# Two group-normalised Fourier convolution layers added to the input, eight batches

A Trainium2 kernel in raw Bass, and a series of changes to it. Each change is traced through the code, then its result is given.

For each of eight batches the tensor engine takes 16 channel pairs through row and column DFTs, and the scalar engine squares the input and copies results from PSUM to SBUF. The vector and gpsimd engines compute the statistics and the weighted sums over spectra, layer 0's in quads of four pairs; `prod_v`, `prod_g`, `tacc` and the PSUM bank `mid` are reused from stage to stage and from batch to batch. Steps 1 to 9 of the next batch finish both layers of the batch before it, and from step 10 a second pass transforms the sum back and adds it to a fresh load of `x` in `x2`. Every engine runs `body(1)` and a loop from 2 to `B`, and every engine but sync, which has its own code for batch 0, also a first `body(0)` and a last `body(B)`. Ordering between engines is by hand-counted semaphores, most of whose targets are expressions of the batch number.

## The kernel

This version passes the check below.

~~~python
import math
import numpy as np
import concourse.bass as bass
from concourse import mybir
from contextlib import ExitStack
FP32 = mybir.dt.float32
BF16 = mybir.dt.bfloat16
ALU = mybir.AluOpType
ACT = mybir.ActivationFunctionType
AX = mybir.AxisListType
B, C, H, W = 8, 32, 512, 512
K0 = 32
K1 = 12
M1 = 2 * K1
P = 128
NJ = H // P
NW = W // P
NP = C // 2
NQ = 4
PQ = NP // NQ
HO = C // 2
GROUP = 2 * H * W
EPS = 1e-5
MATS = ["rc", "rs", "rcn", "dc", "ah", "ahr0", "ahi0", "rc1", "rs1", "rcn1", "s1", "s1r0", "s1i0",
        "qc", "qs", "qsn", "pc", "ps", "psn", "ident"]
MAT_AT = {name: n * P for n, name in enumerate(MATS)}
SUMS = ["ones", "sums", "w8", "w4", "ysum"]
SUM_AT = {name: len(MATS) * P + n for n, name in enumerate(SUMS)}
ROW_DFT = len(MATS) * P + 8
COL_DFT = ROW_DFT + NJ * 2 * K0
ROW_INV = COL_DFT + NW * 2 * K0
COL_INV = ROW_INV + H
NCONST = COL_INV + W
def constants():
    t = np.zeros((P, NCONST), np.float64)
    def z(i, cs, k):
        return 64 * i + 32 * cs + k
    def g(o, i, k):
        return 64 * o + 32 * i + k
    def put(name, row, col, v):
        t[row, MAT_AT[name] + col] += v
    for i in range(2):
        for o in range(2):
            for k in range(K0):
                put("rc", z(i, 0, k), g(o, i, k), 1)
                put("rcn", z(i, 0, k), g(o, i, k), -1)
                put("rs", z(i, 1, k), g(o, i, k), -1)
            for i2 in range(2):
                put("dc", z(i2, 0, 0), g(o, i, 0), -0.5)
            for m in range(M1):
                j, sign = (m, -1) if m < K1 else (M1 - m, 1)
                put("rc1", z(i, 0, j), g(o, i, m), 1)
                put("rcn1", z(i, 0, j), g(o, i, m), -1)
                put("rs1", z(i, 1, j), g(o, i, m), sign)
    for o in range(2):
        for i in range(2):
            for rep in range(2):
                for k in range(K0):
                    put("ah", g(o, i, k), g(rep, o, k), 0.5)
                    put("ahr0", g(o, i, k), g(rep, o, k), 0.25 if k else 0.5)
                    put("ahi0", g(o, i, k), g(rep, o, k), 0.25 if k else 0)
                for m in range(K1):
                    put("s1", g(o, i, m), g(rep, o, m), 1)
                for m in range(1, K1):
                    put("s1r0", g(o, i, m), g(rep, o, m), 0.5)
                    put("s1i0", g(o, i, m), g(rep, o, m), 0.5)
                for m in range(K1, M1):
                    put("s1r0", g(o, i, M1 - m), g(rep, o, m), 0.5)
                    put("s1i0", g(o, i, M1 - m), g(rep, o, m), -0.5)
                for i2 in range(2):
                    put("s1r0", g(o, i, 0), g(rep, i2, 0), 0.5 if i2 == o else -0.5)
            for k in range(K0):
                put("qc", g(o, i, k), k, 1)
                put("qs", g(o, i, k), 64 + k, 1)
                put("qsn", g(o, i, k), 64 + k, -1)
            for m in range(M1):
                r = m if m < K1 else K0 + m - K1
                put("pc", g(o, i, m), r, 1)
                put("ps", g(o, i, m), 64 + r, 1)
                put("psn", g(o, i, m), 64 + r, -1)
    t[:, SUM_AT["ones"]] = 1
    t[:, MAT_AT["ident"]:MAT_AT["ident"] + P] = np.eye(P)
    for i in range(2):
        t[z(i, 0, 0), SUM_AT["sums"]] = 1
        t[g(0, i, 0), SUM_AT["w4"]] = -4
        t[g(0, i, 0), SUM_AT["ysum"]] = 2
    t[0:64, SUM_AT["w8"]] = 8
    def angle(a, b, n):
        return 2 * np.pi * np.mod(np.multiply.outer(a, b), n) / n
    part, kx = np.arange(P), np.arange(K0)
    for j in range(NJ):
        a = angle(NJ * part + j, kx, H)
        t[:, ROW_DFT + 64 * j:ROW_DFT + 64 * j + 64] = np.concatenate([np.cos(a), np.sin(a)], 1)
        a = angle(P * j + part, kx, W)
        t[:, COL_DFT + 64 * j:COL_DFT + 64 * j + 64] = np.concatenate([np.cos(a), np.sin(a)], 1)
        rows = np.concatenate([kx, np.arange(H - K1, H)])
        a = angle(rows, NJ * part + j, H)
        t[0:K0 + K1, ROW_INV + P * j:ROW_INV + P * j + P] = np.cos(a)
        t[64:64 + K0 + K1, ROW_INV + P * j:ROW_INV + P * j + P] = np.sin(a)
    gain = np.where(kx == 0, 1.0, 2.0)[:, None] / (H * W)
    a = angle(kx, np.arange(W), W)
    for i in range(2):
        t[64 * i:64 * i + 32, COL_INV:COL_INV + W] = gain * np.cos(a)
        t[64 * i + 32:64 * i + 64, COL_INV:COL_INV + W] = -gain * np.sin(a)
    return t.astype(np.float32)
STEPS = NP
QUAD_STEP = [7, 10, 13]
QUAD_CHUNKS = [[2, 1, 1], [2, 1, 1], [2, 1, 1]]
LAST_QUAD_STEP, CROSS_STEP, CC_STEP, L1_STEP, PV_STEP = 1, 3, 4, 5, 9
PASS2 = {10: 3, 11: 3, 12: 3, 13: 3, 14: 2, 15: 2}
assert sum(PASS2.values()) == NP
NO4 = 4
NO2 = 2
NY = 4
U1 = HO // NO2
def conv_preact_two_layers(nc, x, coeff_re, coeff_im, proj, w1_re, w1_im, w2_re, w2_im, table, out):
    xv = x.rearrange("b c (p j) w -> b c p (j w)", j=NJ)
    ov = out.rearrange("b c (p j) w -> b c p (j w)", j=NJ)
    ctx = ExitStack()
    with ctx:
        def sb(name, shape, dt=FP32):
            return ctx.enter_context(nc.sbuf_tensor(name, shape, dt))
        def sem(name):
            return ctx.enter_context(nc.semaphore(name))
        def view(t, offset, dims, parts=P, part0=0):
            row = t[:].ap[0][0]
            return bass.AP(tensor=t[:].tensor, offset=part0 * row + offset, ap=[[row, parts], *dims])
        const = sb("const", [P, NCONST])
        w0 = sb("w0", [P, HO, NQ, K0, 2, PQ])
        w1 = sb("w1", [P, HO, 2, NP, K1])
        x1 = sb("x1", [P, 4, NJ * W])
        x2 = sb("x2", [P, 4, NJ * W])
        rows = sb("rows", [P, W])
        cols = sb("cols", [P, NW, P])
        zq = sb("zq", [P, 2 * PQ, 2, K0])
        xt = sb("xt", [P, 2, NP, K0])
        xb = sb("xb", [P, 2, NP, K1])
        junk = sb("junk", [P, 2, 1024], BF16)
        sq = sb("sq", [P, NP, 4])
        prod_v = sb("prod_v", [P, 1024])
        prod_g = sb("prod_g", [P, 2, 1024])
        tacc = sb("tacc", [P, 2, HO, K0])
        tq = sb("tq", [P, 2, 2, NO4, K0])
        xab = sb("xab", [P, 2, K0, 2, PQ])
        xab1 = sb("xab1", [P, 2, 2, NP, K1])
        vacc = sb("vacc", [P, 2, HO, K1])
        csb = sb("csb", [P, NP, 2, 2, K0])
        gsb = sb("gsb", [P, 2, H])
        st = sb("st", [P, 5, PQ])
        var0 = sb("var0", [P, NP])
        rr0 = sb("rr0", [P, 2, PQ])
        st1 = sb("st1", [P, 4, NP])
        rr1 = sb("rr1", [P, 2, NP])
        dq = sb("dq", [P, 2, NP])
        expo = sb("expo", [P, NP])
        ah = csb[:, 0:8, :, :, :].rearrange("p a i r k -> p (a i r k)").rearrange("p (r n) -> p r n", r=2)
        def bank(name):
            return ctx.enter_context(nc.psum_tensor(name, [P, 512], FP32))
        fa = bank("fa")
        ft = bank("ft")
        zb = bank("zb")
        mid = bank("mid")
        yb = [bank(f"y{n}") for n in range(NY)]
        def mat(name):
            return const[:, MAT_AT[name]:MAT_AT[name] + P]
        def total(name):
            return const[:, SUM_AT[name]:SUM_AT[name] + 1].broadcast_to([P, P])
        def half(name, o):
            return const[64 * o:64 * o + 64, MAT_AT[name]:MAT_AT[name] + P]
        row_dft = const[:, ROW_DFT:COL_DFT].rearrange("p (j n) -> p j n", j=NJ)
        col_dft = const[:, COL_DFT:ROW_INV].rearrange("p (j n) -> p j n", j=NW)
        row_inv = const[:, ROW_INV:COL_INV]
        col_inv = const[:, COL_INV:NCONST]
        coef = [x2[:, n, :].rearrange("p (r n) -> p r n", r=2) for n in (0, 1)]
        wst = [x2[:, n, :].rearrange("p (i q k s c) -> p i q k s c", i=2, q=NQ, k=K0, s=2) for n in (2, 3)]
        projb = prod_g[:, 0, 0:P]
        s_const = sem("s_const")
        s_zero = sem("s_zero")
        s_proj = sem("s_proj")
        s_w1 = sem("s_w1")
        s_coef = [sem("s_coef0"), sem("s_coef1")]
        s_wc = sem("s_wc")
        s_wst = sem("s_wst")
        s_w0 = [sem("s_w0a"), sem("s_w0b")]
        s_x1 = [sem(f"s_x1_{n}") for n in range(4)]
        s_x2 = [sem(f"s_x2_{n}") for n in range(4)]
        s_out = [sem(f"s_out_{n}") for n in range(4)]
        s_fa = sem("s_fa")
        s_sq = sem("s_sq")
        s_junk = sem("s_junk")
        s_rows = sem("s_rows")
        s_ft = sem("s_ft")
        s_cols = sem("s_cols")
        s_zb = sem("s_zb")
        s_zq = sem("s_zq")
        s_quad = sem("s_quad")
        s_keep = sem("s_keep")
        s_st = sem("s_st")
        s_rs = sem("s_rs")
        s_rr = sem("s_rr")
        s_xab = sem("s_xab")
        s_pv0 = sem("s_pv0")
        s_pg0 = sem("s_pg0")
        s_red = sem("s_red")
        s_tacc = sem("s_tacc")
        s_cross = sem("s_cross")
        s_ah = sem("s_ah")
        s_cadd = sem("s_cadd")
        s_cmul = sem("s_cmul")
        s_cred = sem("s_cred")
        s_tot = sem("s_tot")
        s_st1 = sem("s_st1")
        s_rs1 = sem("s_rs1")
        s_rr1 = sem("s_rr1")
        s_cc = sem("s_cc")
        s_ccc = sem("s_ccc")
        s_l1 = sem("s_l1")
        s_x1s = sem("s_x1s")
        s_xab1 = sem("s_xab1")
        s_pv1 = sem("s_pv1")
        s_pg1 = sem("s_pg1")
        s_red1 = sem("s_red1")
        s_pv = sem("s_pv")
        s_cs = sem("s_cs")
        s_gp = sem("s_gp")
        s_gs = sem("s_gs")
        s_y = sem("s_y")
        s_add = sem("s_add")
        block = ctx.enter_context(nc.Block())
        def is_zero(b):
            return isinstance(b, int) and b == 0
        def pass2_pairs(s):
            first = sum(n for step, n in PASS2.items() if step < s)
            return range(first, first + PASS2.get(s, 0))
        def quad_chunks(s):
            for q, start in enumerate(QUAD_STEP):
                done = 0
                for n, count in enumerate(QUAD_CHUNKS[q]):
                    for t in range(done, done + count):
                        if s == start + n:
                            yield q, t
                    done += count
        @block.sync
        def _(sp):
            def load_pass1(b, s):
                if s >= 2 or not is_zero(b):
                    sp.wait_ge(s_fa, b * NP + s - 1)
                    sp.wait_ge(s_sq, b * NP + s - 1)
                for m in (2 * s, 2 * s + 1):
                    sp.dma_start(x1[:, m % 4, :], xv[b, m]).then_inc(s_x1[m % 4], 16)
            def load_pass2(a, k):
                for m in (2 * k, 2 * k + 1):
                    n = m % 4
                    if m >= 4 or not is_zero(a):
                        sp.wait_ge(s_out[n], a * 128 + 16 * (m // 4))
                    sp.dma_start(x2[:, n, :], xv[a, m]).then_inc(s_x2[n], 16)
            sp.dma_start(const[:, :], table).then_inc(s_const, 16)
            def load_coef(k):
                n = k % 2
                if k >= 2:
                    sp.wait_ge(s_wc, 4 * (k - 1))
                for r, src in enumerate((coeff_re, coeff_im)):
                    for kg in range(4):
                        sp.dma_start(coef[n][32 * kg:32 * kg + 32, r, :],
                                     src[:, 8 * kg + k].rearrange("r j c -> r (j c)")).then_inc(s_coef[n], 16)
            def scatter_w0(k):
                sp.wait_ge(s_wst, 8 * (k + 1))
                for kg in range(4):
                    for o in range(2):
                        for i in range(2):
                            part = 64 * o + 32 * i + 8 * kg + k
                            src = wst[k % 2][32 * kg + o:32 * kg + 32:2, i].rearrange("p q k s c -> p (q k s c)")
                            dst = w0[part:part + 1].rearrange("p o q k s c -> p o (q k s c)")
                            sp.dma_start(dst, src).then_inc(s_w0[k % 2], 16)
            def body(b):
                for s in range(STEPS):
                    load_pass1(b, s)
                    for k in pass2_pairs(s):
                        load_pass2(b - 1, k)
            load_pass1(0, 0)
            load_coef(0)
            load_coef(1)
            for s in range(STEPS):
                if s + 1 < STEPS:
                    load_pass1(0, s + 1)
                if s < 8:
                    scatter_w0(s)
                    if s + 2 < 8:
                        load_coef(s + 2)
            sp.wait_ge(s_w0[0], 64 * 16)
            sp.wait_ge(s_w0[1], 64 * 16)
            body(1)
            with sp.Fori(2, B) as b:
                body(b)
            for k in range(NP):
                load_pass2(B - 1, k)
        @block.tensor
        def _(pe):
            def wc_products(k):
                pe.wait_ge(s_coef[k % 2], 8 * 16 * (k // 2 + 1))
                for r in range(2):
                    for hh in range(2):
                        u = 4 * k + 2 * r + hh
                        if u >= NY:
                            pe.wait_ge(s_wst, 2 * (u - NY + 1))
                        nc.tensor.matmul(yb[u % NY][:, :], projb, coef[k % 2][:, r, 512 * hh:512 * hh + 512],
                                         start=True, stop=True).then_inc(s_wc, 1)
            def transposes(b, s):
                pe.wait_ge(s_rows, b * NP + s + 1)
                if s or not is_zero(b):
                    pe.wait_ge(s_cols, b * NP + s)
                for w in range(NW):
                    last = nc.tensor.transpose(ft[:, P * w:P * w + P], rows[:, P * w:P * w + P], mat("ident"))
                last.then_inc(s_ft, 1)
            def row_transform(b, s):
                if s or not is_zero(b):
                    pe.wait_ge(s_rows, b * NP + s)
                for i in range(2):
                    m = 2 * s + i
                    pe.wait_ge(s_x1[m % 4], b * 128 + 16 * (m // 4 + 1))
                for j in range(NJ):
                    for i in range(2):
                        slot = (2 * s + i) % 4
                        last = nc.tensor.matmul(fa[64 * i:64 * i + 64, :], row_dft[:, j, :],
                                                x1[:, slot, W * j:W * j + W],
                                                start=(j == 0), stop=(j == NJ - 1))
                last.then_inc(s_fa, 1)
            def col_transform(b, s):
                pe.wait_ge(s_cols, b * NP + s + 1)
                if s or not is_zero(b):
                    pe.wait_ge(s_zq, b * NP + s)
                for w in range(NW):
                    last = nc.tensor.matmul(zb[:, 0:2 * K0], cols[:, w, :], col_dft[:, w, :],
                                            start=(w == 0), stop=(w == NW - 1))
                last.then_inc(s_zb, 1)
            def quad_spectra(b, q):
                pe.wait_ge(s_zq, b * NP + PQ * (q + 1))
                pe.wait_ge(s_sq, b * NP + PQ * (q + 1))
                if q:
                    pe.wait_ge(s_keep, 2 * (NQ * b + q))
                    pe.wait_ge(s_xab, 2 * (NQ * b + q))
                z = zq[:, PQ * (q % 2):PQ * (q % 2) + PQ]
                nc.tensor.matmul(mid[:, 0:16], total("ones"), sq[:, PQ * q:PQ * q + PQ, :], start=True, stop=True)
                nc.tensor.matmul(mid[:, 16:20], total("sums"), z[:, :, 0, 0], start=True, stop=True)
                for at, n, c, sn, cn in ((128, K0, "rc", "rs", "rcn"), (384, K1, "rc1", "rs1", "rcn1")):
                    re = mid[:, at:at + PQ * n]
                    im = mid[:, at + PQ * n:at + 2 * PQ * n]
                    nc.tensor.matmul(re, mat(c), z[:, :, 0, 0:n], start=True, stop=False)
                    nc.tensor.matmul(re, mat(sn), z[:, :, 1, 0:n], start=False, stop=False)
                    nc.tensor.matmul(re.rearrange("p (a k) -> p a k", k=n)[:, :, 0], mat("dc"), z[:, :, 0, 0],
                                     start=False, stop=True)
                    nc.tensor.matmul(im, mat(sn), z[:, :, 0, 0:n], start=True, stop=False)
                    last = nc.tensor.matmul(im, mat(cn), z[:, :, 1, 0:n], start=False, stop=True)
                last.then_inc(s_quad, 1)
            def cross_spectra(a):
                pe.wait_ge(s_keep, 2 * NQ * (a + 1))
                pe.wait_ge(s_xab, 2 * NQ * (a + 1))
                pe.wait_ge(s_red, 32 * (a + 1))
                pe.wait_ge(s_tacc, 12 * (a + 1))
                for r, col0 in enumerate(("ahr0", "ahi0")):
                    if r:
                        pe.wait_ge(s_ah, 2 * a + 1)
                        pe.wait_ge(s_cadd, 2 * a + 1)
                    m3 = mid[:, :].rearrange("p (a k) -> p a k", k=K0)
                    nc.tensor.matmul(m3[:, :, 1:K0], mat("ah"), tacc[:, r, :, 1:K0], start=True, stop=True)
                    nc.tensor.matmul(m3[:, :, 0], mat(col0), tacc[:, r, :, 0], start=True, stop=True)\
                        .then_inc(s_cross, 1)
            def cross_totals(a):
                pe.wait_ge(s_cred, 2 * (a + 1))
                pe.wait_ge(s_ah, 2 * (a + 1))
                nc.tensor.matmul(mid[:, 0:NP], total("w8"), dq[:, 0, :], start=True, stop=False)
                nc.tensor.matmul(mid[:, 0:NP], total("w8"), dq[:, 1, :], start=False, stop=False)
                p0 = prod_v[:, 0:512].rearrange("p (a k) -> p a k", k=K0)
                nc.tensor.matmul(mid[:, 0:NP], total("w4"), p0[:, :, 0], start=False, stop=True)
                a0 = ah[:, 0, :].rearrange("p (a k) -> p a k", k=K0)
                nc.tensor.matmul(mid[:, NP:2 * NP], total("ysum"), a0[:, :, 0], start=True, stop=True)\
                    .then_inc(s_tot, 1)
            def inverse_input_l0(a):
                for u in range(4):
                    o, r = u // 2, u % 2
                    if u == 0:
                        pe.wait_ge(s_st1, 5 * a + 2)
                    else:
                        pe.wait_ge(s_ccc, 4 * a + u)
                    k = slice(64 * o, 64 * o + 64)
                    nc.tensor.matmul(mid[:, :], half("qc", o), tacc[k, r], start=True, stop=False)
                    nc.tensor.matmul(mid[:, :], half("qs" if r else "qsn", o), tacc[k, 1 - r],
                                     start=False, stop=True).then_inc(s_cc, 1)
            def layer1_input(a):
                pe.wait_ge(s_ccc, 4 * (a + 1))
                for r, col0 in enumerate(("s1r0", "s1i0")):
                    m3 = mid[:, 192 * r:192 * r + 192].rearrange("p (a k) -> p a k", k=K1)
                    nc.tensor.matmul(m3[:, :, 1:K1], mat("s1"), tacc[:, r, :, 1:K1], start=True, stop=True)
                    last = nc.tensor.matmul(m3[:, :, 0], mat(col0), tacc[:, r, :, 0], start=True, stop=True)
                last.then_inc(s_l1, 1)
            def inverse_input_l1(a, after):
                pe.wait_ge(s_red1, 2 * U1 * (a + 1))
                for sem_, count in after:
                    pe.wait_ge(sem_, count)
                for u in range(4):
                    o, r = u // 2, u % 2
                    if u:
                        pe.wait_ge(s_cs, 4 * a + u)
                    k = slice(64 * o, 64 * o + 64)
                    nc.tensor.matmul(mid[:, 0:192], half("pc", o), vacc[k, r], start=True, stop=False)
                    nc.tensor.matmul(mid[:, 0:192], half("ps" if r else "psn", o), vacc[k, 1 - r],
                                     start=False, stop=True).then_inc(s_pv, 1)
            def inverse_rows(a, k, ft_uses):
                if k == 0:
                    pe.wait_ge(s_cs, 4 * (a + 1))
                if k or not is_zero(a):
                    pe.wait_ge(s_gs, a * NP + k)
                pe.wait_ge(s_cols, ft_uses)
                nc.tensor.matmul(ft[:, :], csb[:, k].rearrange("p i r k -> p (i r k)"), row_inv,
                                 start=True, stop=True).then_inc(s_gp, 1)
            def inverse_cols(a, k):
                pe.wait_ge(s_gs, a * NP + k + 1)
                for j in range(NJ):
                    for i in range(2):
                        u = 8 * k + 2 * j + i
                        pe.wait_ge(s_add, a * 128 + max(u - NY + 1, 0))
                        nc.tensor.matmul(yb[u % NY][:, :], gsb[64 * i:64 * i + 64, k % 2, P * j:P * j + P],
                                         col_inv[64 * i:64 * i + 64, :], start=True, stop=True).then_inc(s_y, 1)
            def gp_uses(a, pairs_done):
                if pairs_done or not is_zero(a):
                    pe.wait_ge(s_gs, a * NP + pairs_done)
            def body(b, first, last):
                a = b - 1
                done = 0
                for s in range(STEPS):
                    if s or not first:
                        if not (last and s):
                            if not first:
                                gp_uses(a, done)
                            transposes(b, s - 1)
                    if not last:
                        row_transform(b, s)
                    if s or not first:
                        if not (last and s):
                            col_transform(b, s - 1)
                    if first and s < 8:
                        if s == 0:
                            pe.wait_ge(s_proj, 4 * 16)
                        wc_products(s)
                    if not first:
                        if s == LAST_QUAD_STEP:
                            quad_spectra(a, NQ - 1)
                        if s == CROSS_STEP:
                            cross_spectra(a)
                        if s == CC_STEP:
                            cross_totals(a)
                            inverse_input_l0(a)
                        if s == L1_STEP:
                            layer1_input(a)
                        if s == PV_STEP:
                            nq = NQ * b + 1 if not last else NQ * b
                            inverse_input_l1(a, [(s_keep, 2 * nq), (s_xab, 2 * nq)])
                    if not last and s in QUAD_STEP:
                        q = QUAD_STEP.index(s)
                        if q == 0 and not first:
                            pe.wait_ge(s_x1s, a + 1)
                        if q == 1 and not first:
                            pe.wait_ge(s_cs, 4 * (a + 1))
                        quad_spectra(b, q)
                    if not first:
                        for k in pass2_pairs(s):
                            uses = b * NP + s if not last else b * NP
                            inverse_rows(a, k, uses)
                            inverse_cols(a, k)
                            done = k + 1
            pe.wait_ge(s_const, 16)
            body(0, True, False)
            body(1, False, False)
            with pe.Fori(2, B) as b:
                body(b, False, False)
            body(B, False, True)
        @block.scalar
        def _(act):
            def copy(dst, src):
                return nc.scalar.activation(dst, src, ACT.Copy)
            def squares(b, s):
                for i in range(2):
                    m = 2 * s + i
                    act.wait_ge(s_x1[m % 4], b * 128 + 16 * (m // 4 + 1))
                    if i == 0 and not is_zero(b):
                        act.wait_ge(s_quad, NQ * (b - 1) + s // PQ + 1)
                    for hh in range(2):
                        if i or hh == 0:
                            act.wait_ge(s_junk, 3 * NP * b + 3 * s + 2 * i + hh - (1 if i else 0))
                        else:
                            act.wait_ge(s_sq, NP * b + s)
                        last = nc.scalar.activation(junk[:, hh, :], x1[:, m % 4, 1024 * hh:1024 * hh + 1024], ACT.Square,
                                                    accum_out=sq[:, s, 2 * i + hh:2 * i + hh + 1])
                        if i == 0 or hh == 0:
                            last.then_inc(s_junk, 1)
                last.then_inc(s_sq, 1)
            def copy_rows(b, s):
                act.wait_ge(s_fa, b * NP + s + 1)
                if s or not is_zero(b):
                    act.wait_ge(s_ft, b * NP + s)
                copy(rows[:, :], fa[:, :]).then_inc(s_rows, 1)
            def copy_cols(b, s):
                act.wait_ge(s_ft, b * NP + s + 1)
                if s or not is_zero(b):
                    act.wait_ge(s_zb, b * NP + s)
                copy(cols[:, :, :].rearrange("p a b -> p (a b)"), ft[:, :]).then_inc(s_cols, 1)
            def copy_spectrum(b, s):
                act.wait_ge(s_zb, b * NP + s + 1)
                if s >= 8 or not is_zero(b):
                    act.wait_ge(s_quad, NQ * b + (s - 8) // PQ + 1)
                copy(zq[:, s % (2 * PQ)].rearrange("p t k -> p (t k)"), zb[:, 0:2 * K0]).then_inc(s_zq, 1)
            def keep_quad(b, q):
                act.wait_ge(s_quad, NQ * b + q + 1)
                if q == 0 and not is_zero(b):
                    act.wait_ge(s_xab1, 2 * b)
                for dst, at, n in ((xt, 128, K0), (xb, 384, K1)):
                    copy(dst[:, :, PQ * q:PQ * q + PQ, :],
                         mid[:, at:at + 2 * PQ * n].rearrange("p (r a k) -> p r a k", r=2, k=n)).then_inc(s_keep, 1)
            def copy_cross(a):
                act.wait_ge(s_gp, NP * a)
                for r in range(2):
                    act.wait_ge(s_cross, 2 * a + r + 1)
                    copy(ah[:, r, :], mid[:, :]).then_inc(s_ah, 1)
            def copy_inverse_input(a):
                for u in range(4):
                    o, r = u // 2, u % 2
                    act.wait_ge(s_cc, 4 * a + u + 1)
                    copy(csb[:, :, o, r, :], mid[:, :].rearrange("p (a k) -> p a k", k=K0)).then_inc(s_ccc, 1)
            def copy_inverse_rows(a, k):
                act.wait_ge(s_gp, a * NP + k + 1)
                act.wait_ge(s_y, a * 128 + 8 * max(k - 1, 0))
                copy(gsb[:, k % 2, :], ft[:, :]).then_inc(s_gs, 1)
            def store(a, k):
                for i in range(2):
                    m = 2 * k + i
                    act.wait_ge(s_add, a * 128 + 8 * (k + 1) - 1 + i)
                    act.dma_start(ov[a, m], x2[:, m % 4, :]).then_inc(s_out[m % 4], 16)
            def body(b, first, last):
                a = b - 1
                for s in range(STEPS):
                    if (s or not first) and not (last and s):
                        copy_cols(b, s - 1)
                    if not last:
                        squares(b, s)
                        copy_rows(b, s)
                    if (s or not first) and not (last and s):
                        copy_spectrum(b, s - 1)
                    if not first:
                        if s == LAST_QUAD_STEP:
                            keep_quad(a, NQ - 1)
                        if s == CROSS_STEP:
                            copy_cross(a)
                        if s == CC_STEP:
                            copy_inverse_input(a)
                    if not last and s in QUAD_STEP:
                        keep_quad(b, QUAD_STEP.index(s))
                    if not first:
                        for k in pass2_pairs(s):
                            copy_inverse_rows(a, k)
                            if k:
                                store(a, k - 1)
                if not first:
                    store(a, NP - 1)
            act.wait_ge(s_zero, 2)
            for kg in range(4):
                act.dma_start(prod_g[32 * kg:32 * kg + 32, 0, 32 * kg:32 * kg + 32],
                              proj.rearrange("o r -> r o"), allow_slow_non_contiguous=True).then_inc(s_proj, 16)
            for n, (src, slot) in enumerate(((w1_re, 0), (w1_im, 1), (w2_re, 0), (w2_im, 1))):
                for o in range(2):
                    for i in range(2):
                        part = 64 * o + 32 * i + K1 * (n // 2)
                        for ho in range(HO):
                            act.dma_start(w1[part:part + K1, ho, slot], src[i::2, 2 * ho + o].rearrange("c x y -> x c y"),
                                          allow_slow_non_contiguous=True).then_inc(s_w1, 16)
            body(0, True, False)
            body(1, False, False)
            with act.Fori(2, B) as b:
                body(b, False, False)
            body(B, False, True)
            for n in range(4):
                act.wait_ge(s_out[n], 16 * B * C // 4)
        @block.vector
        def _(dve):
            def to_staging(k):
                if k >= 2:
                    dve.wait_ge(s_w0[k % 2], 16 * 16 * (k // 2))
                for r in range(2):
                    for hh in range(2):
                        u = 4 * k + 2 * r + hh
                        dve.wait_ge(s_wc, u + 1)
                        for i in range(2):
                            src = yb[u % NY][:, :].rearrange("p (k q c i) -> p i q k c", q=NQ, c=PQ, i=2)[:, i]
                            dst = wst[k % 2][:, i, :, 16 * hh:16 * hh + 16, r, :]
                            nc.vector.tensor_copy(dst, src).then_inc(s_wst, 1)
            def quad_statistics(b, q):
                n = NQ * b + q
                dve.wait_ge(s_keep, 2 * (n + 1))
                nc.vector.tensor_reduce(st[:, 0, :], mid[:, 0:16].rearrange("p (a n) -> p a n", n=4), AX.X, ALU.add)\
                    .then_inc(s_st, 1)
                nc.vector.tensor_scalar(st[:, 1, :], mid[:, 16:20], 1.0 / GROUP, None, ALU.mult).then_inc(s_st, 1)
                dve.wait_ge(s_st, 5 * n + 2)
                nc.vector.tensor_tensor(st[:, 2, :], st[:, 1, :], st[:, 1, :], ALU.mult).then_inc(s_st, 1)
                dve.wait_ge(s_st, 5 * n + 3)
                v = var0[:, PQ * q:PQ * q + PQ]
                nc.vector.scalar_tensor_tensor(v, st[:, 0, :], 1.0 / GROUP, st[:, 2, :], ALU.mult, ALU.subtract)\
                    .then_inc(s_st, 1)
                dve.wait_ge(s_st, 5 * n + 4)
                nc.vector.tensor_scalar(st[:, 3, :], v, 0.0, EPS, ALU.max, ALU.add).then_inc(s_st, 1)
                dve.wait_ge(s_rs, n + 1)
                nc.vector.tensor_scalar(rr0[:, 0, :], rr0[:, 1, :], -1.0, None, ALU.mult).then_inc(s_rr, 1)
                if q or not is_zero(b):
                    dve.wait_ge(s_pg0, 4 * n)
                    dve.wait_ge(s_pv0, 4 * n)
                dve.wait_ge(s_rr, n + 1)
                nc.vector.tensor_tensor(view(xab, 0, [[260, 2], [1, PQ], [8, K0]]),
                                        view(mid, 128, [[0, 2], [K0, PQ], [1, K0]]),
                                        view(rr0, PQ, [[0, 2], [1, PQ], [0, K0]]), ALU.mult).then_inc(s_xab, 1)
                nc.vector.tensor_tensor(view(xab, 4, [[252, 2], [1, PQ], [8, K0]]),
                                        view(mid, 256, [[0, 2], [K0, PQ], [1, K0]]),
                                        view(rr0, 0, [[PQ, 2], [1, PQ], [0, K0]]), ALU.mult).then_inc(s_xab, 1)
            def mix_chunk(b, q, t):
                n = 4 * (NQ * b + q) + t
                if q:
                    dst = tq[:, t % 2]
                    if q > 1 or t > 1:
                        dve.wait_ge(s_tacc, 12 * b + 4 * (q - 1) + t - 1)
                    elif not is_zero(b):
                        dve.wait_ge(s_tacc, 12 * b)
                else:
                    dst = tacc[:, :, NO4 * t:NO4 * t + NO4, :]
                    if not is_zero(b) and t == 0:
                        dve.wait_ge(s_l1, b)
                        dve.wait_ge(s_cc, 4 * b)
                dve.wait_ge(s_xab, 2 * (NQ * b + q + 1))
                if q or t:
                    dve.wait_ge(s_red, 2 * n - 1)
                elif not is_zero(b):
                    dve.wait_ge(s_red1, 2 * U1 * b)
                pr = prod_v[:, :].rearrange("p (o n) -> p o n", o=NO4)
                nc.vector.tensor_tensor(pr, w0[:, NO4 * t:NO4 * t + NO4, q].rearrange("p o k s c -> p o (k s c)"),
                                        view(xab, 0, [[0, NO4], [1, 256]]), ALU.mult).then_inc(s_pv0, 1)
                dve.wait_ge(s_pv0, n + 1)
                nc.vector.tensor_reduce(dst[:, 0], prod_v[:, :].rearrange("p (o k n) -> p o k n", o=NO4, k=K0),
                                        AX.X, ALU.add).then_inc(s_red, 1)
                dve.wait_ge(s_pg0, n + 1)
                nc.vector.tensor_reduce(dst[:, 1],
                                        prod_g[:, t % 2, :].rearrange("p (o k n) -> p o k n", o=NO4, k=K0),
                                        AX.X, ALU.add).then_inc(s_red, 1)
            def cross_terms(a):
                dve.wait_ge(s_keep, 2 * NQ * (a + 1))
                dve.wait_ge(s_red, 8 * NQ * (a + 1))
                for r in range(2):
                    c = prod_v[:, 512 * r:512 * r + 512]
                    dve.wait_ge(s_ah, 2 * a + r + 1)
                    nc.vector.tensor_tensor(c, mid[:, :], xt[:, r].rearrange("p a k -> p (a k)"), ALU.add)\
                        .then_inc(s_cadd, 1)
                    dve.wait_ge(s_cadd, 2 * a + r + 1)
                    nc.vector.tensor_tensor(c, c, ah[:, r, :], ALU.mult).then_inc(s_cmul, 1)
                    dve.wait_ge(s_cmul, 2 * a + r + 1)
                    nc.vector.tensor_reduce(dq[:, r, :], c.rearrange("p (a k) -> p a k", k=K0), AX.X, ALU.add)\
                        .then_inc(s_cred, 1)
            def layer1_statistics(a):
                dve.wait_ge(s_tot, a + 1)
                nc.vector.scalar_tensor_tensor(st1[:, 0, :], mid[:, 0:NP], 1.0 / (GROUP * H * W), var0[:, :],
                                               ALU.mult, ALU.add).then_inc(s_st1, 1)
                nc.vector.tensor_scalar(st1[:, 1, :], mid[:, NP:2 * NP], 1.0 / GROUP, None, ALU.mult)\
                    .then_inc(s_st1, 1)
                dve.wait_ge(s_st1, 5 * a + 2)
                nc.vector.tensor_tensor(st1[:, 2, :], st1[:, 1, :], st1[:, 1, :], ALU.mult).then_inc(s_st1, 1)
                dve.wait_ge(s_st1, 5 * a + 3)
                nc.vector.tensor_tensor(st1[:, 3, :], st1[:, 0, :], st1[:, 2, :], ALU.subtract).then_inc(s_st1, 1)
                dve.wait_ge(s_st1, 5 * a + 4)
                nc.vector.tensor_scalar(st1[:, 0, :], st1[:, 3, :], 0.0, EPS, ALU.max, ALU.add).then_inc(s_st1, 1)
                dve.wait_ge(s_rs1, a + 1)
                nc.vector.tensor_scalar(rr1[:, 0, :], rr1[:, 1, :], -1.0, None, ALU.mult).then_inc(s_rr1, 1)
            def layer1_spectrum(a):
                dve.wait_ge(s_l1, a + 1)
                flat = xb[:, :, :, :].rearrange("p r a k -> p (r a k)")
                nc.vector.tensor_tensor(flat, flat, mid[:, 0:384], ALU.add).then_inc(s_x1s, 1)
                dve.wait_ge(s_x1s, a + 1)
                dve.wait_ge(s_rr1, a + 1)
                nc.vector.tensor_tensor(view(xab1, 0, [[576, 2], [K1, NP], [1, K1]]),
                                        view(xb, 0, [[0, 2], [K1, NP], [1, K1]]),
                                        view(rr1, NP, [[0, 2], [1, NP], [0, K1]]), ALU.mult).then_inc(s_xab1, 1)
                nc.vector.tensor_tensor(view(xab1, 192, [[192, 2], [K1, NP], [1, K1]]),
                                        view(xb, 192, [[0, 2], [K1, NP], [1, K1]]),
                                        view(rr1, 0, [[NP, 2], [1, NP], [0, K1]]), ALU.mult).then_inc(s_xab1, 1)
                dve.wait_ge(s_xab1, 2 * (a + 1))
            def layer1_mix(a):
                for t in range(U1):
                    n = U1 * a + t
                    if t:
                        dve.wait_ge(s_red1, 2 * n - 1)
                    else:
                        dve.wait_ge(s_cred, 2 * (a + 1))
                    pr = prod_v[:, 0:384 * NO2].rearrange("p (o n) -> p o n", o=NO2)
                    nc.vector.tensor_tensor(pr, w1[:, NO2 * t:NO2 * t + NO2].rearrange("p o s c k -> p o (s c k)"),
                                            view(xab1, 0, [[0, NO2], [1, 384]]), ALU.mult).then_inc(s_pv1, 1)
                    dve.wait_ge(s_pv1, n + 1)
                    nc.vector.tensor_reduce(vacc[:, 0, NO2 * t:NO2 * t + NO2, :],
                                            view(prod_v, 0, [[384, NO2], [1, K1], [K1, 32]]), AX.X, ALU.add)\
                        .then_inc(s_red1, 1)
                    dve.wait_ge(s_pg1, n + 1)
                    nc.vector.tensor_reduce(vacc[:, 1, NO2 * t:NO2 * t + NO2, :],
                                            view(prod_g, 1024 * (t % 2), [[384, NO2], [1, K1], [K1, 32]]),
                                            AX.X, ALU.add).then_inc(s_red1, 1)
            def add_inverse_input(a):
                for u in range(4):
                    o, r = u // 2, u % 2
                    dve.wait_ge(s_pv, 4 * a + u + 1)
                    if u == 0:
                        dve.wait_ge(s_ccc, 4 * (a + 1))
                    c = csb[:, :, o, r, 0:K1]
                    nc.vector.tensor_tensor(c, c, mid[:, 0:192].rearrange("p (a k) -> p a k", k=K1), ALU.add)\
                        .then_inc(s_cs, 1)
            def add_pair(a, k):
                for i in range(2):
                    m = 2 * k + i
                    dve.wait_ge(s_x2[m % 4], a * 128 + 16 * (m // 4 + 1))
                for j in range(NJ):
                    for i in range(2):
                        u = 8 * k + 2 * j + i
                        dve.wait_ge(s_y, a * 128 + u + 1)
                        xs = x2[:, (2 * k + i) % 4, W * j:W * j + W]
                        nc.vector.tensor_tensor(xs, yb[u % NY][:, :], xs, ALU.add).then_inc(s_add, 1)
            def body(b, first, last):
                a = b - 1
                for s in range(STEPS):
                    if first and s < 8:
                        to_staging(s)
                        if s == 7:
                            dve.wait_ge(s_w0[0], 64 * 16)
                            dve.wait_ge(s_w0[1], 64 * 16)
                    if not first:
                        if s == LAST_QUAD_STEP:
                            quad_statistics(a, NQ - 1)
                            for t in range(4):
                                mix_chunk(a, NQ - 1, t)
                        if s == CROSS_STEP:
                            cross_terms(a)
                        if s == CC_STEP:
                            layer1_statistics(a)
                        if s == L1_STEP:
                            layer1_spectrum(a)
                            layer1_mix(a)
                        if s == PV_STEP:
                            add_inverse_input(a)
                    if not last:
                        if s in QUAD_STEP:
                            quad_statistics(b, QUAD_STEP.index(s))
                        for q, t in quad_chunks(s):
                            mix_chunk(b, q, t)
                    if not first:
                        for k in pass2_pairs(s):
                            add_pair(a, k)
            body(0, True, False)
            dve.wait_ge(s_w1, 4 * 4 * HO * 16)
            body(1, False, False)
            with dve.Fori(2, B) as b:
                body(b, False, False)
            body(B, False, True)
        @block.gpsimd
        def _(pool):
            def inverse_std(b, q):
                n = NQ * b + q
                pool.wait_ge(s_st, 5 * (n + 1))
                if q or not is_zero(b):
                    pool.wait_ge(s_xab, 2 * n)
                nc.gpsimd.tensor_tensor(rr0[:, 1, :], st[:, 3, :], expo[:, 0:PQ], ALU.pow).then_inc(s_rs, 1)
            def mix_chunk(b, q, t):
                n = 4 * (NQ * b + q) + t
                pool.wait_ge(s_xab, 2 * (NQ * b + q + 1))
                if q or t > 1 or not is_zero(b):
                    pool.wait_ge(s_red, 2 * (n - 1))
                pr = prod_g[:, t % 2, :].rearrange("p (o n) -> p o n", o=NO4)
                nc.gpsimd.tensor_tensor(pr, w0[:, NO4 * t:NO4 * t + NO4, q].rearrange("p o k s c -> p o (k s c)"),
                                        view(xab, 256, [[0, NO4], [1, 256]]), ALU.mult).then_inc(s_pg0, 1)
            def accumulate(b, q, t):
                n = 4 * (NQ * b + q) + t
                pool.wait_ge(s_red, 2 * (n + 1))
                if q > 1:
                    pool.wait_ge(s_tacc, 12 * b + 4 * (q - 2) + t + 1)
                c = tacc[:, :, NO4 * t:NO4 * t + NO4, :]
                nc.gpsimd.tensor_tensor(c, c, tq[:, t % 2], ALU.add).then_inc(s_tacc, 1)
            def mix_chunks(b, chunks):
                chunks = list(chunks)
                for n, (q, t) in enumerate(chunks):
                    mix_chunk(b, q, t)
                    if n and chunks[n - 1][0]:
                        accumulate(b, *chunks[n - 1])
                if chunks and chunks[-1][0]:
                    accumulate(b, *chunks[-1])
            def layer1_std(a):
                pool.wait_ge(s_st1, 5 * (a + 1))
                pool.wait_ge(s_xab1, 2 * a)
                nc.gpsimd.tensor_tensor(rr1[:, 1, :], st1[:, 0, :], expo[:, :], ALU.pow).then_inc(s_rs1, 1)
            def layer1_mix(a):
                pool.wait_ge(s_xab1, 2 * (a + 1))
                for t in range(U1):
                    n = U1 * a + t
                    if t >= 2:
                        pool.wait_ge(s_red1, 2 * (n - 1))
                    else:
                        pool.wait_ge(s_red, 32 * (a + 1))
                    pr = prod_g[:, t % 2, 0:384 * NO2].rearrange("p (o n) -> p o n", o=NO2)
                    nc.gpsimd.tensor_tensor(pr, w1[:, NO2 * t:NO2 * t + NO2].rearrange("p o s c k -> p o (s c k)"),
                                            view(xab1, 384, [[0, NO2], [1, 384]]), ALU.mult).then_inc(s_pg1, 1)
            def body(b, first, last):
                a = b - 1
                for s in range(STEPS):
                    if not first:
                        if s == LAST_QUAD_STEP:
                            inverse_std(a, NQ - 1)
                            mix_chunks(a, [(NQ - 1, t) for t in range(4)])
                        if s == CC_STEP:
                            layer1_std(a)
                        if s == L1_STEP:
                            layer1_mix(a)
                    if not last:
                        if s in QUAD_STEP:
                            if s == QUAD_STEP[0] and not first:
                                pool.wait_ge(s_red1, 2 * U1 * b)
                            inverse_std(b, QUAD_STEP.index(s))
                        mix_chunks(b, quad_chunks(s))
            nc.gpsimd.memset(w1[:, :, :, :, :], 0.0).then_inc(s_zero, 1)
            nc.gpsimd.memset(prod_g[:, 0, 0:P], 0.0).then_inc(s_zero, 1)
            nc.gpsimd.memset(expo[:, :], -0.5).then_inc(s_zero, 1)
            pool.wait_ge(s_zero, 3)
            pool.wait_ge(s_w0[0], 64 * 16)
            pool.wait_ge(s_w0[1], 64 * 16)
            body(0, True, False)
            pool.wait_ge(s_w1, 4 * 4 * HO * 16)
            body(1, False, False)
            with pool.Fori(2, B) as b:
                body(b, False, False)
            body(B, False, True)
_INS = ["x", "L0_conv_coeff_real", "L0_conv_coeff_imag", "L0_conv_proj",
        "L1_conv_w1_real", "L1_conv_w1_imag", "L1_conv_w2_real", "L1_conv_w2_imag"]
def kernel(**inputs):
    import numpy as _np
    import concourse.bacc as _bacc
    from concourse import mybir as _mybir
    from concourse.bass_utils import run_bass_kernel_spmd as _run
    nc = _bacc.Bacc("TRN2", target_bir_lowering=False, num_devices=1, dynamic_dma_scratch_size=1024)
    arrays, args = {}, []
    for name, a in [(n, inputs[n]) for n in _INS] + [("table", constants())]:
        a = _np.ascontiguousarray(a)
        arrays[f"in_{name}_dram"] = a
        args.append(nc.dram_tensor(f"in_{name}_dram", a.shape, _mybir.dt.from_np(a.dtype), kind="ExternalInput").ap())
    args.append(nc.dram_tensor("out_0_dram", (B, C, H, W), _mybir.dt.float32, kind="ExternalOutput").ap())
    conv_preact_two_layers(nc, *args)
    r = _run(nc, [arrays], core_ids=[0])
    return r.results[0]["out_0_dram"]
~~~

## The check

Each version is built for the chip and then run in the instruction-level simulator with its race detector on. The run must end, and the outputs must be finite and agree with the reference within bounds. A version can fail by a data race (a PSUM bank conflict among them), a semaphore race, a deadlock, NaN or inf, wrong values, a read of memory that it has not written, or a refusal by the build. The simulator fills memory that was never written with NaN and refuses most reads of bytes that still belong to an earlier tile.

## Change 1, to the kernel above

~~~diff
--- before.py
+++ after.py
@@ -272,11 +272,6 @@
                             src = wst[k % 2][32 * kg + o:32 * kg + 32:2, i].rearrange("p q k s c -> p (q k s c)")
                             dst = w0[part:part + 1].rearrange("p o q k s c -> p o (q k s c)")
                             sp.dma_start(dst, src).then_inc(s_w0[k % 2], 16)
-            def body(b):
-                for s in range(STEPS):
-                    load_pass1(b, s)
-                    for k in pass2_pairs(s):
-                        load_pass2(b - 1, k)
             load_pass1(0, 0)
             load_coef(0)
             load_coef(1)
@@ -289,9 +284,11 @@
                         load_coef(s + 2)
             sp.wait_ge(s_w0[0], 64 * 16)
             sp.wait_ge(s_w0[1], 64 * 16)
-            body(1)
-            with sp.Fori(2, B) as b:
-                body(b)
+            with sp.Fori(1, B) as b:
+                for s in range(STEPS):
+                    load_pass1(b, s)
+                    for k in pass2_pairs(s):
+                        load_pass2(b - 1, k)
             for k in range(NP):
                 load_pass2(B - 1, k)
         @block.tensor
@@ -470,8 +467,7 @@
                             done = k + 1
             pe.wait_ge(s_const, 16)
             body(0, True, False)
-            body(1, False, False)
-            with pe.Fori(2, B) as b:
+            with pe.Fori(1, B) as b:
                 body(b, False, False)
             body(B, False, True)
         @block.scalar
@@ -573,8 +569,7 @@
                             act.dma_start(w1[part:part + K1, ho, slot], src[i::2, 2 * ho + o].rearrange("c x y -> x c y"),
                                           allow_slow_non_contiguous=True).then_inc(s_w1, 16)
             body(0, True, False)
-            body(1, False, False)
-            with act.Fori(2, B) as b:
+            with act.Fori(1, B) as b:
                 body(b, False, False)
             body(B, False, True)
             for n in range(4):
@@ -687,6 +682,8 @@
                                         view(rr1, 0, [[NP, 2], [1, NP], [0, K1]]), ALU.mult).then_inc(s_xab1, 1)
                 dve.wait_ge(s_xab1, 2 * (a + 1))
             def layer1_mix(a):
+                if is_zero(a):
+                    dve.wait_ge(s_w1, 4 * 4 * HO * 16)
                 for t in range(U1):
                     n = U1 * a + t
                     if t:
@@ -754,9 +751,7 @@
                         for k in pass2_pairs(s):
                             add_pair(a, k)
             body(0, True, False)
-            dve.wait_ge(s_w1, 4 * 4 * HO * 16)
-            body(1, False, False)
-            with dve.Fori(2, B) as b:
+            with dve.Fori(1, B) as b:
                 body(b, False, False)
             body(B, False, True)
         @block.gpsimd
@@ -796,6 +791,8 @@
                 nc.gpsimd.tensor_tensor(rr1[:, 1, :], st1[:, 0, :], expo[:, :], ALU.pow).then_inc(s_rs1, 1)
             def layer1_mix(a):
                 pool.wait_ge(s_xab1, 2 * (a + 1))
+                if is_zero(a):
+                    pool.wait_ge(s_w1, 4 * 4 * HO * 16)
                 for t in range(U1):
                     n = U1 * a + t
                     if t >= 2:
@@ -829,9 +826,7 @@
             pool.wait_ge(s_w0[0], 64 * 16)
             pool.wait_ge(s_w0[1], 64 * 16)
             body(0, True, False)
-            pool.wait_ge(s_w1, 4 * 4 * HO * 16)
-            body(1, False, False)
-            with pool.Fori(2, B) as b:
+            with pool.Fori(1, B) as b:
                 body(b, False, False)
             body(B, False, True)
 _INS = ["x", "L0_conv_coeff_real", "L0_conv_coeff_imag", "L0_conv_proj",
~~~

Every engine's peeled `body(1)` becomes the first pass of a loop from 1 to `B`, and the `s_w1` waits move from ahead of `body(1)` into the two `layer1_mix` functions under `is_zero(a)`. Two things are to be checked: whether the first reads of `w1` on both engines come after a reached `s_w1` count, and whether waits with `a` equal to zero, such as those on `s_out`, are met.

`w1` is filled by 4 × 2 × 2 × 16 = 256 DMAs on the scalar queue, each adding 16 to `s_w1`, so `4 * 4 * HO * 16` = 4096 means that all have landed. Both waits for it now stand under `if is_zero(a):`, and `is_zero` is `isinstance(b, int) and b == 0`, decided while the kernel is built. `layer1_mix` is called only under `if not first:`, so `body(0, True, False)` never builds it. In the loop `a = b - 1` is a run-time value and no `int`; in `body(B, False, True)` it is 7. Neither wait is emitted.

At `a` = 0 the last waits ahead of the vector engine's chunk 0 are therefore for `s_xab1` and `s_cred`, and it multiplies by `w1` with the DMAs unawaited. The gpsimd product has the same gap, but needs the `s_xab1` count that the vector engine raises just ahead of its own read.

The `s_out` waits for `m < 4` are now emitted, with the value `a * 128` = 0 on the first trip, and are met. The read of `w1` remains a data race.

Verdict: it fails with a data race.

Result: the version failed with a data race.

~~~text
RaceCondition: Single-core race (core 0)
READ(w1) without proper synchronization with prior op WRITE(w1) that updates s_w1 to 16, but this READ only waited on s_w1 >= 0. The prior op is SDMA packets on HWDGE queue of Activation (qActDynamicHW) engines 0,1,2,3,4,5,6,7,8,9,10,11 (#4 on engine 0).
Prior Instruction I-2898 : ACT DMACopy out=[dt.float32@w1_set:[[6144, 12], [12, 16], [1, 12]]] in=[dt.float32@in_L1_conv_w1_real_dram_set:[[12, 12], [9216, 16], [1, 12]]] queue=qActDynamicHW mode=Copy oob_is_err=True cce_op=AluOpType.bypass single_packet=False ant_dge_precooked=True  update:S[s_w1]+=16
[cut]
~~~

## Change 2, to the kernel above

~~~diff
--- before.py
+++ after.py
@@ -272,11 +272,6 @@
                             src = wst[k % 2][32 * kg + o:32 * kg + 32:2, i].rearrange("p q k s c -> p (q k s c)")
                             dst = w0[part:part + 1].rearrange("p o q k s c -> p o (q k s c)")
                             sp.dma_start(dst, src).then_inc(s_w0[k % 2], 16)
-            def body(b):
-                for s in range(STEPS):
-                    load_pass1(b, s)
-                    for k in pass2_pairs(s):
-                        load_pass2(b - 1, k)
             load_pass1(0, 0)
             load_coef(0)
             load_coef(1)
@@ -289,9 +284,11 @@
                         load_coef(s + 2)
             sp.wait_ge(s_w0[0], 64 * 16)
             sp.wait_ge(s_w0[1], 64 * 16)
-            body(1)
-            with sp.Fori(2, B) as b:
-                body(b)
+            with sp.Fori(1, B) as b:
+                for s in range(STEPS):
+                    load_pass1(b, s)
+                    for k in pass2_pairs(s):
+                        load_pass2(b - 1, k)
             for k in range(NP):
                 load_pass2(B - 1, k)
         @block.tensor
@@ -470,8 +467,7 @@
                             done = k + 1
             pe.wait_ge(s_const, 16)
             body(0, True, False)
-            body(1, False, False)
-            with pe.Fori(2, B) as b:
+            with pe.Fori(1, B) as b:
                 body(b, False, False)
             body(B, False, True)
         @block.scalar
@@ -573,8 +569,7 @@
                             act.dma_start(w1[part:part + K1, ho, slot], src[i::2, 2 * ho + o].rearrange("c x y -> x c y"),
                                           allow_slow_non_contiguous=True).then_inc(s_w1, 16)
             body(0, True, False)
-            body(1, False, False)
-            with act.Fori(2, B) as b:
+            with act.Fori(1, B) as b:
                 body(b, False, False)
             body(B, False, True)
             for n in range(4):
@@ -594,7 +589,7 @@
                             nc.vector.tensor_copy(dst, src).then_inc(s_wst, 1)
             def quad_statistics(b, q):
                 n = NQ * b + q
-                dve.wait_ge(s_keep, 2 * (n + 1))
+                dve.wait_ge(s_quad, n + 1)
                 nc.vector.tensor_reduce(st[:, 0, :], mid[:, 0:16].rearrange("p (a n) -> p a n", n=4), AX.X, ALU.add)\
                     .then_inc(s_st, 1)
                 nc.vector.tensor_scalar(st[:, 1, :], mid[:, 16:20], 1.0 / GROUP, None, ALU.mult).then_inc(s_st, 1)
@@ -755,8 +750,7 @@
                             add_pair(a, k)
             body(0, True, False)
             dve.wait_ge(s_w1, 4 * 4 * HO * 16)
-            body(1, False, False)
-            with dve.Fori(2, B) as b:
+            with dve.Fori(1, B) as b:
                 body(b, False, False)
             body(B, False, True)
         @block.gpsimd
@@ -830,8 +824,7 @@
             pool.wait_ge(s_w0[1], 64 * 16)
             body(0, True, False)
             pool.wait_ge(s_w1, 4 * 4 * HO * 16)
-            body(1, False, False)
-            with pool.Fori(2, B) as b:
+            with pool.Fori(1, B) as b:
                 body(b, False, False)
             body(B, False, True)
 _INS = ["x", "L0_conv_coeff_real", "L0_conv_coeff_imag", "L0_conv_proj",
~~~

All five engines run batch 1 inside a loop from 1 to `B`, and `quad_statistics` on the vector engine first waits for `s_quad` instead of `s_keep`. Two things are to be checked: whether the reads of `mid` by `quad_statistics` and `keep_quad` are free of conflict, and whether `quad_spectra` and `inverse_input_l1` overwrite `mid` only after both readers have finished.

`mid` is `[P, 512]` in FP32, one 2 KiB bank on 128 partitions. The last matmul of `quad_spectra` raises `s_quad` to `NQ * b + q + 1`. `keep_quad` waits for that count on the scalar engine and then copies columns 128 to 383 and 384 to 479, raising `s_keep` once for each. On the vector engine `dve.wait_ge(s_quad, n + 1)`, with `n = NQ * b + q`, asks for the same count before reducing `mid[:, 0:16]`. One increment releases both engines, and no wait puts either read behind the other. The Trainium skill's PSUM page counts two engines on one bank and quadrant as a collision, two reads of disjoint columns included. Quad 0 of batch 0 already meets this.

The overwrites are ordered. For `q` ≥ 1 `quad_spectra` waits for `s_keep` and `s_xab` at `2 * (NQ * b + q)`: two copies and two multiplies per earlier quad, the multiplies being the vector engine's last reads. `inverse_input_l1` at step 9 asks `2 * (NQ * b + 1)` of both, or `2 * NQ * b` in the last body. These waits hold back the tensor engine only, so the two readers still collide.

Verdict: it fails with a data race.

Result: the version failed with a data race.

~~~text
PsumBankConflict: PSUM bank conflict (core 0): DVE READ(mid) and the earlier Activation READ(mid) both use PSUM bank 3, partitions 0-31, and nothing orders them: the earlier instruction is Activation instruction #316 and engine DVE is only synchronized with Activation instructions through #308. Two engines may not access one 2048-byte PSUM bank within the same 32-partition quadrant at the same time, reads included and whether or not their bytes overlap (here partitions 0-127 on Activation and 0-127 on DVE): the bank is one single-ported RAM per partition and the hardware does not arbitrate. On trn2 the NEFF runs to completion and NRT reports TRAINIUM_NC_ERROR_TYPE_PSUM_COLLISION (NRT_EXEC_COMPLETED_WITH_ERR, code 1004), a colliding read can return corrupted data and a colliding Activation or DVE write is mostly dropped; measured for every pairing of a PE write, an Activation read or write and a DVE read or write in one block, clean across quadrants and across banks. Order the two with a semaphore wait, or put them on different banks. (neuron-cc's scheduler fences such pairs, in a pass concourse does not run; Tile serializes the accesses to each PSUM bank.)
[cut]
~~~

## Change 3, to the kernel above

~~~diff
--- before.py
+++ after.py
@@ -272,11 +272,6 @@
                             src = wst[k % 2][32 * kg + o:32 * kg + 32:2, i].rearrange("p q k s c -> p (q k s c)")
                             dst = w0[part:part + 1].rearrange("p o q k s c -> p o (q k s c)")
                             sp.dma_start(dst, src).then_inc(s_w0[k % 2], 16)
-            def body(b):
-                for s in range(STEPS):
-                    load_pass1(b, s)
-                    for k in pass2_pairs(s):
-                        load_pass2(b - 1, k)
             load_pass1(0, 0)
             load_coef(0)
             load_coef(1)
@@ -289,9 +284,11 @@
                         load_coef(s + 2)
             sp.wait_ge(s_w0[0], 64 * 16)
             sp.wait_ge(s_w0[1], 64 * 16)
-            body(1)
-            with sp.Fori(2, B) as b:
-                body(b)
+            with sp.Fori(1, B) as b:
+                for s in range(STEPS):
+                    load_pass1(b, s)
+                    for k in pass2_pairs(s):
+                        load_pass2(b - 1, k)
             for k in range(NP):
                 load_pass2(B - 1, k)
         @block.tensor
@@ -470,8 +467,7 @@
                             done = k + 1
             pe.wait_ge(s_const, 16)
             body(0, True, False)
-            body(1, False, False)
-            with pe.Fori(2, B) as b:
+            with pe.Fori(1, B) as b:
                 body(b, False, False)
             body(B, False, True)
         @block.scalar
@@ -573,8 +569,7 @@
                             act.dma_start(w1[part:part + K1, ho, slot], src[i::2, 2 * ho + o].rearrange("c x y -> x c y"),
                                           allow_slow_non_contiguous=True).then_inc(s_w1, 16)
             body(0, True, False)
-            body(1, False, False)
-            with act.Fori(2, B) as b:
+            with act.Fori(1, B) as b:
                 body(b, False, False)
             body(B, False, True)
             for n in range(4):
@@ -648,13 +643,13 @@
                                         AX.X, ALU.add).then_inc(s_red, 1)
             def cross_terms(a):
                 dve.wait_ge(s_keep, 2 * NQ * (a + 1))
-                dve.wait_ge(s_red, 8 * NQ * (a + 1))
                 for r in range(2):
                     c = prod_v[:, 512 * r:512 * r + 512]
-                    dve.wait_ge(s_ah, 2 * a + r + 1)
+                    dve.wait_ge(s_cross, 2 * a + r + 1)
                     nc.vector.tensor_tensor(c, mid[:, :], xt[:, r].rearrange("p a k -> p (a k)"), ALU.add)\
                         .then_inc(s_cadd, 1)
                     dve.wait_ge(s_cadd, 2 * a + r + 1)
+                    dve.wait_ge(s_ah, 2 * a + r + 1)
                     nc.vector.tensor_tensor(c, c, ah[:, r, :], ALU.mult).then_inc(s_cmul, 1)
                     dve.wait_ge(s_cmul, 2 * a + r + 1)
                     nc.vector.tensor_reduce(dq[:, r, :], c.rearrange("p (a k) -> p a k", k=K0), AX.X, ALU.add)\
@@ -755,8 +750,7 @@
                             add_pair(a, k)
             body(0, True, False)
             dve.wait_ge(s_w1, 4 * 4 * HO * 16)
-            body(1, False, False)
-            with dve.Fori(2, B) as b:
+            with dve.Fori(1, B) as b:
                 body(b, False, False)
             body(B, False, True)
         @block.gpsimd
@@ -830,8 +824,7 @@
             pool.wait_ge(s_w0[1], 64 * 16)
             body(0, True, False)
             pool.wait_ge(s_w1, 4 * 4 * HO * 16)
-            body(1, False, False)
-            with pool.Fori(2, B) as b:
+            with pool.Fori(1, B) as b:
                 body(b, False, False)
             body(B, False, True)
 _INS = ["x", "L0_conv_coeff_real", "L0_conv_coeff_imag", "L0_conv_proj",
~~~

All five engines run batch 1 inside a loop from 1 to `B`, and `cross_terms` drops its `s_red` wait, adds from `mid` after `s_cross`, and waits for `s_ah` before the multiply. Two things are to be checked: whether `prod_v` is overwritten only after the last `mix_chunk` reduction has read it, and whether `cross_terms` and `copy_cross` may both read `mid` after `s_cross`.

`mix_chunk` raises `s_red` twice for each of 16 chunks, 32 a batch, and the first of each two belongs to the reduction that reads `prod_v`. `cross_spectra` waits on the tensor engine with `pe.wait_ge(s_red, 32 * (a + 1))` before the matmuls that raise `s_cross`. `cross_terms` writes `prod_v` only after `s_cross` reaches `2 * a + r + 1`. The count of `32 * (a + 1)` therefore still stands between the last reduction and the first write, by way of the tensor engine, and `prod_v` is safe.

`mid` is one 2 KiB bank, and `s_cross` now has two waiters for the same value. `copy_cross` waits for `2 * a + r + 1` and copies all 512 columns into `ah[:, r, :]`; `cross_terms` waits for the same number and adds the same 512 columns. The vector engine's `s_ah` wait comes only after its add, and the scalar engine has no wait on `s_cadd`. Both read 128 partitions of one bank with nothing between them, which the Trainium skill's PSUM page lists as a collision even for two reads. This already happens at `r` = 0 of the first batch.

Verdict: it fails with a data race.

Result: the version failed with a data race.

~~~text
PsumBankConflict: PSUM bank conflict (core 0): Activation READ(mid) and the earlier DVE READ(mid) both use PSUM bank 3, partitions 0-31, and nothing orders them: the earlier instruction is DVE instruction #145 and engine Activation is only synchronized with DVE instructions through #144. Two engines may not access one 2048-byte PSUM bank within the same 32-partition quadrant at the same time, reads included and whether or not their bytes overlap (here partitions 0-127 on DVE and 0-127 on Activation): the bank is one single-ported RAM per partition and the hardware does not arbitrate. On trn2 the NEFF runs to completion and NRT reports TRAINIUM_NC_ERROR_TYPE_PSUM_COLLISION (NRT_EXEC_COMPLETED_WITH_ERR, code 1004), a colliding read can return corrupted data and a colliding Activation or DVE write is mostly dropped; measured for every pairing of a PE write, an Activation read or write and a DVE read or write in one block, clean across quadrants and across banks. Order the two with a semaphore wait, or put them on different banks. (neuron-cc's scheduler fences such pairs, in a pass concourse does not run; Tile serializes the accesses to each PSUM bank.)
[cut]
~~~

## Change 4, to the kernel above

~~~diff
--- before.py
+++ after.py
@@ -470,8 +470,7 @@
                             done = k + 1
             pe.wait_ge(s_const, 16)
             body(0, True, False)
-            body(1, False, False)
-            with pe.Fori(2, B) as b:
+            with pe.Fori(1, B) as b:
                 body(b, False, False)
             body(B, False, True)
         @block.scalar
@@ -829,9 +828,7 @@
             pool.wait_ge(s_w0[0], 64 * 16)
             pool.wait_ge(s_w0[1], 64 * 16)
             body(0, True, False)
-            pool.wait_ge(s_w1, 4 * 4 * HO * 16)
-            body(1, False, False)
-            with pool.Fori(2, B) as b:
+            with pool.Fori(1, B) as b:
                 body(b, False, False)
             body(B, False, True)
 _INS = ["x", "L0_conv_coeff_real", "L0_conv_coeff_imag", "L0_conv_proj",
~~~

The tensor and gpsimd engines run batch 1 inside a loop from 1 to `B`, and the gpsimd engine's own `s_w1` wait is removed. Two things are to be checked: whether the gpsimd `layer1_mix` reads `w1` only after its DMAs have landed, ordered through `s_xab1`, and whether the tensor engine's waits in `gp_uses` and `inverse_rows` are met when the loop's `a` is zero.

The 256 DMAs into `w1` bring `s_w1` to 4096, and the vector engine keeps `dve.wait_ge(s_w1, 4 * 4 * HO * 16)` ahead of its `body(1, False, False)`. `s_xab1` is raised only by the two multiplies of `layer1_spectrum`, which is called under `if not first:` and so stands behind that wait. The gpsimd `layer1_mix` begins with `pool.wait_ge(s_xab1, 2 * (a + 1))`, which is 2 at `a` = 0, ahead of all that engine's reads of `w1`. A count of 2 implies 4096, and nothing writes `w1` later, so its reads are ordered through the vector engine.

In the tensor loop `a` is a run-time value, so `is_zero(a)` is false and two kinds of wait appear that the peeled body left out. `gp_uses(a, 0)` and `inverse_rows(a, 0, …)` ask `s_gs` for `a * NP` = 0 on the first trip and pass. `inverse_rows` also asks `s_cs` for 4, the four adds of step 9, and `s_cols` for 16 + 10 = 26, which `copy_cols` reaches in step 10. Seven trips replace one body and six.

Verdict: it passes the check.

Result: the version passed the check.

## Change 5, on top of change 4

~~~diff
--- before.py
+++ after.py
@@ -470,7 +470,8 @@
                             done = k + 1
             pe.wait_ge(s_const, 16)
             body(0, True, False)
-            with pe.Fori(1, B) as b:
+            body(1, False, False)
+            with pe.Fori(2, B) as b:
                 body(b, False, False)
             body(B, False, True)
         @block.scalar
@@ -753,9 +754,7 @@
                         for k in pass2_pairs(s):
                             add_pair(a, k)
             body(0, True, False)
-            dve.wait_ge(s_w1, 4 * 4 * HO * 16)
-            body(1, False, False)
-            with dve.Fori(2, B) as b:
+            with dve.Fori(1, B) as b:
                 body(b, False, False)
             body(B, False, True)
         @block.gpsimd
@@ -795,6 +794,8 @@
                 nc.gpsimd.tensor_tensor(rr1[:, 1, :], st1[:, 0, :], expo[:, :], ALU.pow).then_inc(s_rs1, 1)
             def layer1_mix(a):
                 pool.wait_ge(s_xab1, 2 * (a + 1))
+                if is_zero(a):
+                    pool.wait_ge(s_w1, 4 * 4 * HO * 16)
                 for t in range(U1):
                     n = U1 * a + t
                     if t >= 2:
~~~

The tensor engine's `body(1)` is peeled again, the vector engine's is folded into its loop without the `s_w1` wait, and the gpsimd `layer1_mix` gains an `s_w1` wait under `is_zero(a)`. Two things are to be checked: whether the vector engine's `layer1_mix` reads `w1` only after its DMAs have landed, and whether the gpsimd engine executes its `s_w1` wait before its first read of `w1`.

The 256 DMAs that fill `w1` are issued from the scalar queue, each adding 16 to `s_w1`. In the version it starts from, the vector engine's `dve.wait_ge(s_w1, 4 * 4 * HO * 16)` ordered both engines' reads, the gpsimd one through `s_xab1`. The diff deletes that line. What step 5 leaves ahead of the vector engine's chunk 0 at `a` = 0 are waits on `s_l1`, `s_x1s`, `s_rr1`, `s_xab1` and `s_cred`, all raised by compute instructions. The DMA page of the Trainium skill makes the full completion count the sign that data has landed, and no wait here asks for it.

The new gpsimd wait stands under `if is_zero(a):`. That engine's loop starts at 1, so `a = b - 1` is a run-time value and `isinstance(b, int)` fails; `body(0, True, False)` skips `layer1_mix`, and `body(B, False, True)` has `a` = 7. The wait is never built, and `s_xab1` no longer implies `s_w1`.

Both engines read `w1` unordered. The gpsimd read needs the `s_xab1` count raised by the vector engine, which that engine raises just ahead of its own read.

Verdict: it fails with a data race.

Result: the version failed with a data race.

~~~text
RaceCondition: Single-core race (core 0)
READ(w1) without proper synchronization with prior op WRITE(w1) that updates s_w1 to 16, but this READ only waited on s_w1 >= 0. The prior op is SDMA packets on HWDGE queue of Activation (qActDynamicHW) engines 0,1,2,3,4,5,6,7,8,9,10,11 (#4 on engine 0).
Prior Instruction I-3826 : ACT DMACopy out=[dt.float32@w1_set:[[6144, 12], [12, 16], [1, 12]]] in=[dt.float32@in_L1_conv_w1_real_dram_set:[[12, 12], [9216, 16], [1, 12]]] queue=qActDynamicHW mode=Copy oob_is_err=True cce_op=AluOpType.bypass single_packet=False ant_dge_precooked=True  update:S[s_w1]+=16
[cut]
~~~

## Change 6, on top of change 4

~~~diff
--- before.py
+++ after.py
@@ -272,11 +272,6 @@
                             src = wst[k % 2][32 * kg + o:32 * kg + 32:2, i].rearrange("p q k s c -> p (q k s c)")
                             dst = w0[part:part + 1].rearrange("p o q k s c -> p o (q k s c)")
                             sp.dma_start(dst, src).then_inc(s_w0[k % 2], 16)
-            def body(b):
-                for s in range(STEPS):
-                    load_pass1(b, s)
-                    for k in pass2_pairs(s):
-                        load_pass2(b - 1, k)
             load_pass1(0, 0)
             load_coef(0)
             load_coef(1)
@@ -289,9 +284,11 @@
                         load_coef(s + 2)
             sp.wait_ge(s_w0[0], 64 * 16)
             sp.wait_ge(s_w0[1], 64 * 16)
-            body(1)
-            with sp.Fori(2, B) as b:
-                body(b)
+            with sp.Fori(1, B) as b:
+                for s in range(STEPS):
+                    load_pass1(b, s)
+                    for k in pass2_pairs(s):
+                        load_pass2(b - 1, k)
             for k in range(NP):
                 load_pass2(B - 1, k)
         @block.tensor
@@ -572,8 +569,7 @@
                             act.dma_start(w1[part:part + K1, ho, slot], src[i::2, 2 * ho + o].rearrange("c x y -> x c y"),
                                           allow_slow_non_contiguous=True).then_inc(s_w1, 16)
             body(0, True, False)
-            body(1, False, False)
-            with act.Fori(2, B) as b:
+            with act.Fori(1, B) as b:
                 body(b, False, False)
             body(B, False, True)
             for n in range(4):
@@ -686,12 +682,10 @@
                                         view(rr1, 0, [[NP, 2], [1, NP], [0, K1]]), ALU.mult).then_inc(s_xab1, 1)
                 dve.wait_ge(s_xab1, 2 * (a + 1))
             def layer1_mix(a):
+                if is_zero(a):
+                    dve.wait_ge(s_w1, 4 * 4 * HO * 16)
                 for t in range(U1):
                     n = U1 * a + t
-                    if t:
-                        dve.wait_ge(s_red1, 2 * n - 1)
-                    else:
-                        dve.wait_ge(s_cred, 2 * (a + 1))
                     pr = prod_v[:, 0:384 * NO2].rearrange("p (o n) -> p o n", o=NO2)
                     nc.vector.tensor_tensor(pr, w1[:, NO2 * t:NO2 * t + NO2].rearrange("p o s c k -> p o (s c k)"),
                                             view(xab1, 0, [[0, NO2], [1, 384]]), ALU.mult).then_inc(s_pv1, 1)
@@ -754,8 +748,7 @@
                             add_pair(a, k)
             body(0, True, False)
             dve.wait_ge(s_w1, 4 * 4 * HO * 16)
-            body(1, False, False)
-            with dve.Fori(2, B) as b:
+            with dve.Fori(1, B) as b:
                 body(b, False, False)
             body(B, False, True)
         @block.gpsimd
@@ -828,6 +821,7 @@
             pool.wait_ge(s_w0[0], 64 * 16)
             pool.wait_ge(s_w0[1], 64 * 16)
             body(0, True, False)
+            pool.wait_ge(s_w1, 4 * 4 * HO * 16)
             with pool.Fori(1, B) as b:
                 body(b, False, False)
             body(B, False, True)
~~~

The sync, scalar and vector loops now start at 1, `s_w1` waits are added, and the vector engine's `layer1_mix` loses its `s_red1` and `s_cred` waits. Two things are to be checked: whether each multiply into `prod_v` is ordered after the previous chunk's `tensor_reduce` of it, and whether the first multiply is ordered after the reads of `prod_v` by `cross_terms` and `cross_totals`.

`layer1_mix` runs `U1` = 8 chunks, each multiplying into `prod_v[:, 0:384 * NO2]`, reducing it into `vacc[:, 0]` and then reducing `prod_g`; each reduction raises `s_red1`. Chunk 1 multiplies into the same columns that chunk 0's first reduction reads. With `dve.wait_ge(s_red1, 2 * n - 1)` gone, the waits between them leave only `s_pg1` at `n + 1`, raised by the gpsimd product of chunk 0, which itself waits for `s_xab1` and `s_red` and not for that reduction. No awaited count shows the reduction complete, so chunk 1's write races with its read. The Trainium skill's VectorE page measures stale data for a read directly behind a write; for a write behind a read with another reduction between it shows no harm, so it is the race detector's rule that is broken.

The first multiply is ordered. `cross_totals` waits for `s_cred` at `2 * (a + 1)`, reads `prod_v`, and raises `s_tot` with its last matmul. `layer1_statistics` waits for `s_tot` at `a + 1` one step earlier on the vector engine. Chunk 0 is covered; chunk 1 is not.

Verdict: it fails with a data race.

Result: the version failed with a data race.

~~~text
RaceCondition: Single-core race (core 0)
WRITE(prod_v) without proper synchronization with prior op READ(prod_v) which is DVE instruction #161, but this WRITE is only synchronized with DVE instructions through #160.
Prior Instruction I-4871 : DVE TensorReduce wait:S[s_pv1]>=R[DVE_tmp_4868] out=[dt.float32@vacc_set:[[384, 128], [1, 24]]] in=[dt.float32@prod_v_set:[[1024, 128], [384, 2], [1, 12], [12, 32]]] op=AluOpType.add axis=AxisListType.X  update:S[s_red1]++1
Current Instruction I-4874 : DVE TensorTensor out=[dt.float32@prod_v_set:[[1024, 128], [1, 768]]] in=[dt.float32@w1_set+768:[[6144, 128], [1, 768]], dt.float32@xab1_set:[[768, 128], [0, 2], [1, 384]]] op=AluOpType.mult  update:S[s_pv1]++1
~~~
